# A change to a kernel

A Trainium2 kernel in Tile for eight cores. Each change is traced through the code before it is run; then its result is given, and at the end why.

## The inputs

From the reference program:

~~~python
kernel_name = 'mk_metaformer_d1_conv_nchw1024_r2_adc235'
~~~

The reference program's inputs, by name, type and shape, before any split over the cores:

~~~text
x: bfloat16 [4, 512, 24, 24]
L0_conv_global_token: bfloat16 [1, 1, 128]
L0_conv_in_proj_w: bfloat16 [512, 128]
L0_conv_conv_w: bfloat16 [256, 4]
L0_conv_conv_b: bfloat16 [256]
L0_conv_x_proj_w: bfloat16 [40, 256]
L0_conv_dt_proj_w: bfloat16 [256, 8]
L0_conv_dt_proj_b: bfloat16 [256]
L0_conv_A_log: bfloat16 [256, 16]
L0_conv_D: bfloat16 [256]
L0_conv_out_proj_w: bfloat16 [128, 256]
L0_ffn_memory_tokens: bfloat16 [256, 128, 512]
L0_ffn_memory_router: bfloat16 [512, 256]
~~~

## The kernel

This version passes the check below.

~~~python
import numpy as np
import concourse.bass as bass
from concourse import mybir
DT = mybir.dt
ACT = mybir.ActivationFunctionType
OP = mybir.AluOpType
F32, BF, F16, U32, I32 = DT.float32, DT.bfloat16, DT.float16, DT.uint32, DT.int32
UNITS = [384, 480, 480, 480, 480]
CHUNKS = [(0, 0, 384), (1, 0, 480), (2, 0, 480), (3, 0, 480), (4, 0, 288), (4, 288, 192)]
NST = 16
HW = 576
LOOK = 10
DVE_HC = set(range(92, 96))
LAG = 3
def input_shard_spec():
    batch = ("core_a", "core_b")
    return {
        "x": (batch, None, None, None),
        "L0_conv_dt_proj_w": ("hbm", None),
        "L0_conv_dt_proj_b": ("hbm",),
        "L0_conv_A_log": ("hbm", None),
        "L0_conv_D": ("hbm",),
        "L0_conv_out_proj_w": (None, "hbm"),
    }
def kernel(tc, ins, outs):
    nc = tc.nc
    x = ins["x"]
    out = outs[0]
    NU, NCH = len(UNITS), len(CHUNKS)
    ut0 = [sum(UNITS[:i]) for i in range(NU)]
    uhw0 = [t // 4 for t in ut0]
    unhw = [t // 4 for t in UNITS]
    cL = [c[2] for c in CHUNKS]
    nhw = [c // 4 for c in cL]
    hw0 = [sum(nhw[:i]) for i in range(NCH)]
    n8 = [n // 8 for n in nhw]
    groups = [list(range(8))]
    from contextlib import ExitStack
    es = ExitStack()
    with es:
        def sb(name, bufs=1):
            return es.enter_context(tc.tile_pool(name=name, bufs=bufs))
        cst = sb("cst")
        wk2 = sb("wk2", 2)
        wk3 = sb("wk3", 3)
        wk4 = sb("wk4", 4)
        whc = sb("whc", LAG + 3)
        ps = es.enter_context(tc.tile_pool(name="ps", bufs=1, space=bass.MemoryType.PSUM))
        psd = es.enter_context(tc.tile_pool(name="psd", bufs=3, space=bass.MemoryType.PSUM))
        def misc(shape, name):
            return ps.tile(shape, F32, name=name, tag="misc", bufs=4)
        def py_tile(shape):
            return ps.tile(shape, F32, name="py", tag="py", bufs=1)
        rcv0 = cst.tile([128, 8, 4], F32, name="rcv0")
        snd1 = [cst.tile([128, 8, 4 * n8[i]], BF, name=f"snd1_{i}") for i in range(NCH)]
        rcv1 = [cst.tile([128, 8, 4 * n8[i]], BF, name=f"rcv1_{i}") for i in range(NCH)]
        res = [cst.tile([128, 16, nhw[i]], BF, name=f"res_{i}") for i in range(NCH)]
        snd2 = [cst.tile([128, 16, n8[i]], BF, name=f"snd2_{i}") for i in range(NCH)]
        rcv3 = cst.tile([128, 8, 256], BF, name="rcv3")
        cdram = [nc.dram_tensor(f"c_scr{i}", [NST, UNITS[i]], BF) for i in range(NU)]
        shared = [rcv0[:], rcv3[:]] + [t[:] for t in rcv1] + [t[:] for t in res]
        cc = es.enter_context(tc.collective(replica_groups=groups, shared_outs=shared, sems=2 + 2 * NCH))
        s_e0, s_e3 = cc.sems[0], cc.sems[1]
        s_e1 = cc.sems[2:2 + NCH]
        s_e2 = cc.sems[2 + NCH:2 + 2 * NCH]
        es.enter_context(tc.manual_schedule())
        xv = x[0].rearrange("(c r) h w -> c r (h w)", r=4)
        xt = cst.tile([128, 4, HW], BF, name="xt")
        alog = cst.tile([128, NST], BF, name="alog")
        nc.scalar.dma_start(out=alog[:], in_=ins["L0_conv_A_log"][:, :])
        nc.sync.dma_start(out=xt[:, :, 0:unhw[0]], in_=xv[:, :, 0:unhw[0]])
        w_all = cst.tile([128, 4, 128], BF, name="w_all")
        nc.sync.dma_start(out=w_all[:], in_=ins["L0_conv_in_proj_w"][:, :].rearrange("(b e) d -> e b d", b=4))
        cw_all = cst.tile([128, 2, 4], BF, name="cw_all")
        nc.sync.dma_start(out=cw_all[:], in_=ins["L0_conv_conv_w"][:, :].rearrange("(b e) k -> e b k", b=2))
        nc.sync.dma_start(out=xt[:, :, unhw[0]:uhw0[2]], in_=xv[:, :, unhw[0]:uhw0[2]])
        cb_all = cst.tile([128, 2, 1], BF, name="cb_all")
        nc.sync.dma_start(out=cb_all[:], in_=ins["L0_conv_conv_b"][:].rearrange("(b e o) -> e b o", b=2, o=1))
        tok = cst.tile([128, 1], BF, name="tok")
        nc.sync.dma_start(out=tok[:], in_=ins["L0_conv_global_token"][0].rearrange("o d -> d o"))
        xw_all = cst.tile([40, 2, 128], BF, name="xw_all")
        nc.sync.dma_start(out=xw_all[:], in_=ins["L0_conv_x_proj_w"][:, :].rearrange("j (b e) -> j b e", b=2))
        dtw = cst.tile([128, 8], BF, name="dtw")
        nc.sync.dma_start(out=dtw[:], in_=ins["L0_conv_dt_proj_w"][:, :])
        dtb = cst.tile([128, 1], BF, name="dtb")
        nc.sync.dma_start(out=dtb[:], in_=ins["L0_conv_dt_proj_b"][:].unsqueeze(1))
        nc.sync.dma_start(out=xt[:, :, uhw0[2]:HW], in_=xv[:, :, uhw0[2]:HW])
        dD = cst.tile([128, 1], BF, name="dD")
        nc.sync.dma_start(out=dD[:], in_=ins["L0_conv_D"][:].unsqueeze(1))
        wo = cst.tile([128, 128], BF, name="wo")
        nc.sync.dma_start(out=wo[:], in_=ins["L0_conv_out_proj_w"][:, :])
        mk = np.ones((8, 128, 2), np.float32)
        for s in range(8):
            for ci in range(2):
                for j in range(n8[ci]):
                    if 1 <= hw0[ci] + s * n8[ci] + j <= 128:
                        mk[s, [b * n8[ci] + j for b in range(4)], ci] = 0.0
        rtr = cst.tile([128, 4, 256], BF, name="rtr")
        nc.sync.dma_start(out=rtr[:], in_=ins["L0_ffn_memory_router"][:, :].rearrange("(c r) m -> c r m", r=4))
        pid = nc.sync.partition_id()
        r64 = nc.sync.snap((pid % 2) * 64)
        lnmask = cst.tile([128, 2], F32, name="lnmask")
        nc.sync.dma_start(out=lnmask[:], in_=nc.inline_tensor(mk, "k_mk")[bass.ds(pid, 1)].rearrange("o k c -> (o k) c"))
        ident = cst.tile([128, 128], BF, name="ident")
        nc.gpsimd.memset(ident[:], 1.0)
        nc.gpsimd.affine_select(
            out=ident[:], in_=ident[:], pattern=[[-1, 128]], compare_op=OP.is_equal, fill=0.0, base=0, channel_multiplier=1
        )
        cM1 = cst.tile([128, 128], F16, name="cM1")
        nc.vector.memset(cM1[:], -1.0 / 512)
        cM1w = cst.tile([128, 512], F16, name="cM1w")
        nc.vector.memset(cM1w[:], 0.0)
        ones512 = cst.tile([128, 1], BF, name="ones512")
        nc.vector.memset(ones512[:], 1.0 / 512)
        vpid = nc.vector.partition_id()
        vhalf = nc.vector.snap(vpid % 2)
        vother = nc.vector.snap((vpid + 1) % 2)
        vbatch = nc.vector.snap(vpid // 2)
        xn = cst.tile([128, 4 + 2304], F16, name="xn")
        nc.vector.memset(xn[:, 0:3], 0.0)
        hst = cst.tile([128, NST, 484], BF, name="hst")
        dAr = cst.tile([128, LOOK + 2, 481], F32, name="dAr")
        nc.vector.memset(dAr[:, :, 0:1], 0.0)
        uT = [cst.tile([128, 2, 514], F16, name=f"u{k}") for k in range(3)]
        dtuT = [cst.tile([128, 514], BF, name=f"dtu{k}") for k in range(2)]
        pads = [cst.tile([128, 4, 4, 128], BF, name=f"pad{k}") for k in range(2)]
        nc.gpsimd.memset(pads[0][:], 0.0)
        for t_ in uT:
            nc.gpsimd.memset(t_[:, :, 480:514], 0.0)
        for t_ in dtuT:
            nc.gpsimd.memset(t_[:, 480:514], 0.0)
        cM0 = cst.tile([128, 128], F16, name="cM0")
        nc.vector.tensor_scalar(out=cM0[:], in0=ident[:], scalar1=-1.0 / 512, scalar2=None, op0=OP.add)
        id16 = cst.tile([128, 128], F32, name="id16")
        nc.vector.tensor_scalar(out=id16[:], in0=ident[:], scalar1=1.0 / 16, scalar2=None, op0=OP.mult)
        halfid = cst.tile([128, 128], BF, name="halfid")
        nc.vector.tensor_scalar(out=halfid[:], in0=ident[:], scalar1=0.5, scalar2=None, op0=OP.mult)
        mask64 = cst.tile([128, 64], BF, name="mask64")
        nc.vector.tensor_tensor(mask64[:], ident[:, 0:64], ident[:, 64:128], op=OP.add)
        m32 = cst.tile([128, 32], BF, name="m32")
        nc.vector.tensor_tensor(m32[:], mask64[:, 0:32], mask64[:, 32:64], op=OP.add)
        mask32 = cst.tile([128, 32, 16], BF, name="mask32")
        nc.vector.tensor_copy(mask32[:], m32[:].unsqueeze(2).to_broadcast([128, 32, 16]))
        nc.gpsimd.memset(pads[1][:], 0.0)
        onesf = cst.tile([128, 128], F32, name="onesf")
        nc.gpsimd.memset(onesf[:], 1.0 / 512)
        one1 = cst.tile([1, 64], F32, name="one1")
        nc.gpsimd.memset(one1[:], 1.0)
        warm = cst.tile([128, 1], F32, name="warm")
        nc.scalar.activation(warm[:], ones512[:], ACT.Exp)
        ex0 = cst.tile([128, NST], F32, name="ex0")
        nc.scalar.activation(ex0[:], alog[:], ACT.Exp)
        nc.scalar.activation(warm[:], ones512[:], ACT.Silu)
        def spin(k):
            pw = misc([128, 512], "spin")
            for _ in range(k):
                nc.tensor.matmul(pw[:], cM1[:], cM1w[:], start=True, stop=True)
        st = {}
        epsT = cst.tile([128, 1], F32, name="epsT")
        nc.gpsimd.memset(epsT[:], 1e-5)
        def rsqrt16_pool(v, c, n, nm, lead=2):
            a = wk3.tile([n, 1], F32, name=f"a_{nm}")
            y = wk3.tile([n, 3], F32, name=f"y_{nm}")
            b = wk3.tile([n, 2], F32, name=f"b_{nm}")
            nc.vector.tensor_scalar(out=a[:], in0=v, scalar1=(1e-6, 1e-5)[c], scalar2=None, op0=OP.add)
            yield lead
            nc.gpsimd.tensor_scalar(
                out=y[:, 0:1].bitcast(I32), in0=a[:].bitcast(I32), scalar1=-0.5, scalar2=float(0x5F3759DF), op0=OP.mult, op1=OP.add
            )
            yield 1
            for k, c_ in ((0, 3.0), (1, 12.0)):
                nc.gpsimd.tensor_scalar(out=b[:, k:k + 1], in0=y[:, k:k + 1], scalar1=y[:, k:k + 1], scalar2=a[:], op0=OP.mult, op1=OP.mult)
                yield 1
                nc.gpsimd.tensor_scalar(
                    out=y[:, k + 1:k + 2], in0=b[:, k:k + 1], scalar1=c_, scalar2=y[:, k:k + 1], op0=OP.subtract, op1=OP.mult
                )
                yield 1 + k
            return y[:, 2:3]
        def rsqrt16(v, eps, n, nm):
            a = wk3.tile([n, 1], F32, name=f"a_{nm}")
            y = wk3.tile([n, 3], F32, name=f"y_{nm}")
            b = wk3.tile([n, 2], F32, name=f"b_{nm}")
            nc.vector.tensor_scalar(out=a[:], in0=v, scalar1=eps, scalar2=None, op0=OP.add)
            yield 1
            nc.vector.tensor_scalar(
                out=y[:, 0:1].bitcast(I32), in0=a[:].bitcast(I32), scalar1=-0.5, scalar2=float(0x5F3759DF), op0=OP.mult, op1=OP.add
            )
            for k, c in ((0, 3.0), (1, 12.0)):
                yield 1
                nc.vector.scalar_tensor_tensor(out=b[:, k:k + 1], in0=y[:, k:k + 1], scalar=a[:], in1=y[:, k:k + 1], op0=OP.mult, op1=OP.mult)
                yield 1
                nc.vector.scalar_tensor_tensor(out=y[:, k + 1:k + 2], in0=b[:, k:k + 1], scalar=c, in1=y[:, k:k + 1], op0=OP.subtract, op1=OP.mult)
            return y[:, 2:3]
        def ln_in(j):
            n, h0_ = unhw[j], uhw0[j]
            pc = py_tile([128, 4, n]) if j == 1 else misc([128, 4, n], "pc")
            for r in range(4):
                for q in range(4):
                    nc.tensor.matmul(pc[:, r, :], (cM0 if q == r else cM1)[:], xt[:, q, h0_:h0_ + n], start=(q == 0), stop=(q == 3))
            yield 1
            sq = wk2.tile([128, 4, n], BF, name="sq")
            if j != 2:
                nc.scalar.activation(sq[:], pc[:], ACT.Square)
            if j > 1:
                pcs = wk2.tile([128, 4, n], F16, name="pcs")
                nc.scalar.activation(pcs[:], pc[:], ACT.Copy)
                pc = pcs
            if j == 2:
                yield 2
                nc.gpsimd.tensor_tensor(sq[:], pc[:], pc[:], op=OP.mult)
                yield 1
            yield 1
            pv = psd.tile([128, 1 + n], F32, name="pb") if j == 1 else misc([128, 1 + n], "pv")
            for r in range(4):
                nc.tensor.matmul(pv[0:n, 0:1], sq[:, r, :], ones512[:], start=(r == 0), stop=(r == 3))
            yield 2
            if j < 2:
                y = yield from rsqrt16(pv[0:n, 0:1], 1e-6, n, "in")
                yield 1
            else:
                y = yield from rsqrt16_pool(pv[0:n, 0:1], 0, n, "in", 1 if j < 4 else 2)
            if j > 1:
                pv = misc([128, 1 + n], "pvb")
            nc.tensor.matmul(pv[:, 1:1 + n], y.to_broadcast([n, 128]), id16[0:n, 0:n], start=True, stop=True)
            yield 1
            rsb = wk2.tile([128, n], F32, name="rsb")
            if j == 1:
                nc.vector.tensor_copy(rsb[:], pv[:, 1:1 + n])
            else:
                nc.scalar.activation(rsb[:], pv[:, 1:1 + n], ACT.Copy)
            yield 3 if j == 3 else 2
            xo = xn[:, 4 + ut0[j]:4 + ut0[j] + UNITS[j]].rearrange("p (h q w s) -> p q s h w", q=2, w=24, s=2)
            pcv = pc[:].rearrange("p (q s) (h w) -> p q s h w", q=2, w=24)
            rsv = rsb[:].rearrange("p (h w) -> p h w", w=24)
            for q in range(2):
                for s in range(2):
                    nc.vector.tensor_tensor(xo[:, q, s], pcv[:, q, s], rsv, op=OP.mult)
        def in_proj(j):
            L = UNITS[j]
            o = 1 if j == 0 else 0
            lo = 0 if j == 0 else ut0[j] + 1
            Lc = L + o
            u = uT[j % 3]
            st[j] = dict(u=u, o=o, Lc=Lc)
            pus = []
            for b in range(2):
                pu = misc([128, Lc], "pu")
                for k in range(4):
                    nc.tensor.matmul(pu[:], wk[:, b, k, :], xn[:, lo + k:lo + k + Lc], start=(k == 0), stop=(k == 3))
                    if k == 1 and j > 0:
                        yield 1
                pus.append(pu)
                yield 1
                if j > 0:
                    continue
                nc.scalar.activation(u[:, b, 0:Lc], pu[:], ACT.Silu, bias=cbf[:, b:b + 1])
            if j > 0:
                st["hold"] = True
                for b, pu in enumerate(pus):
                    nc.scalar.activation(u[:, b, 0:Lc], pu[:], ACT.Silu, bias=cbf[:, b:b + 1])
        def z_of(j):
            L = UNITS[j]
            pz = misc([128, L], "pz")
            nc.tensor.matmul(pz[:], wzT[:], xn[:, 4 + ut0[j]:4 + ut0[j] + L], start=True, stop=True)
            yield 1
            g = wk3.tile([128, L], BF, name="g")
            nc.scalar.activation(g[:], pz[:], ACT.Silu)
            st[j]["g"] = g
        def dt_of(j):
            u, Lc = st[j]["u"], st[j]["Lc"]
            pd = misc([128, Lc], "pd")
            for b in range(2):
                nc.tensor.matmul(pd[:], wdt[:, b, :], u[:, b, 0:Lc], start=(b == 0), stop=(b == 1))
            yield 1
            dtt = wk4.tile([128, Lc], F32, name="dtt")
            nc.scalar.activation(dtt[:], pd[:], ACT.Softplus, bias=dtbf[:])
            st[j]["dt"] = dtt
        def c_of(j, eng):
            L, u, o = UNITS[j], st[j]["u"], st[j]["o"]
            pC = misc([16, L], "pC")
            for b in range(2):
                nc.tensor.matmul(pC[:], xwT[:, b, 24:40], u[:, b, o:o + L], start=(b == 0), stop=(b == 1))
            yield 1
            cs_ = wk2.tile([16, L], BF, name="c_sb")
            if eng is nc.vector:
                eng.tensor_copy(cs_[:], pC[:])
            else:
                eng.activation(cs_[:], pC[:], ACT.Copy)
            nc.sync.dma_start(out=cdram[j][:, :], in_=cs_[:])
            crep = wk2.tile([128, NST, L], BF, name="crep")
            for k in range(4):
                nc.sync.dma_start(
                    out=crep[:, 4 * k:4 * k + 4, :].rearrange("p n t -> p (n t)"),
                    in_=cdram[j][4 * k:4 * k + 4, :].rearrange("n t -> (n t)").unsqueeze(0).to_broadcast([128, 4 * L]),
                )
            st[j]["crep"] = crep
        def b_of(j, eng):
            L, u, o = UNITS[j], st[j]["u"], st[j]["o"]
            nb = (L + 127) // 128
            pB = misc([128, nb, 16], "pB")
            for k in range(nb):
                cs = slice(o + 128 * k, o + 128 * k + 128)
                for b in range(2):
                    nc.tensor.matmul(pB[:, k, :], u[:, b, cs], xwT[:, b, 8:24], start=(b == 0), stop=(b == 1))
            yield 1
            bT = wk2.tile([128, nb, 16], BF, name="bT")
            if eng is nc.vector:
                eng.tensor_copy(bT[:], pB[:])
            else:
                eng.activation(bT[:], pB[:], ACT.Copy)
            yield 3 if j > 1 else 2
            Bd = wk2.tile([128, nb, 32, 16], BF, name="Bd")
            st[j]["Bd"] = Bd
            for k in range(0, nb, 2):
                kk = min(2, nb - k)
                nc.vector.tensor_tensor(
                    Bd[:, k:k + kk],
                    mask32[:].unsqueeze(1).to_broadcast([128, kk, 32, 16]),
                    bT[:, k:k + kk, :].unsqueeze(2).to_broadcast([128, kk, 32, 16]),
                    op=OP.mult,
                )
                yield 1
        def dtu_of(j, eng):
            L, u, o, Lc, dtt = UNITS[j], st[j]["u"], st[j]["o"], st[j]["Lc"], st[j]["dt"]
            nb = (L + 127) // 128
            dtu = dtuT[j % 2]
            eng.tensor_tensor(dtu[:, 0:Lc], dtt[:], u[:, 0, 0:Lc], op=OP.mult)
            yield 1
            pad = pads[j % 2]
            halves = (nc.vector, nc.scalar) if j == 0 else (nc.scalar,)
            pTs = []
            for e_ in halves:
                pT = misc([128, nb, 128], "pT")
                for k in range(nb):
                    nc.tensor.matmul(pT[:, k, :], dtu[:, o + 128 * k:o + 128 * k + 128], ident[:], start=True, stop=True)
                pTs.append(pT)
            yield 1
            for a in range(4):
                rows = slice(32 * a, 32 * a + 32)
                e_, pT = halves[a % len(halves)], pTs[a % len(halves)]
                if e_ is nc.scalar:
                    nc.scalar.activation(pad[rows, 0:nb, a, :], pT[rows], ACT.Copy)
                else:
                    e_.tensor_copy(pad[rows, 0:nb, a, :], pT[rows])
            st[j]["pad"] = pad
            st["lim"] = None
        dAs, pbs, hcs = {}, {}, {}
        def decay(g):
            i, n = divmod(g, NST)
            j, off, L = CHUNKS[i]
            o = st[j]["o"] + off
            dA = dAr[:, g % (LOOK + 2), 0:L + 1]
            nc.scalar.activation(dA[:, 1:L + 1], st[j]["dt"][:, o:o + L], ACT.Exp, scale=Aneg[:, n:n + 1])
            dAs[g] = dA
        def inject(g):
            i, n = divmod(g, NST)
            j, off, L = CHUNKS[i]
            pb = psd.tile([128, 1 + L], F32, name="pb")
            pad, Bd = st[j]["pad"], st[j]["Bd"]
            for q in range(L // 32):
                k, a = divmod(q + off // 32, 4)
                nc.tensor.matmul(pb[:, 1 + 32 * q:33 + 32 * q], pad[:, k, a, :], Bd[:, k, :, n], start=True, stop=True)
            nc.tensor.matmul(pb[:, 0:1], ident[:], st["h"][n], start=True, stop=True)
            pbs[g] = pb
        def scan(g):
            i, n = divmod(g, NST)
            j, off, L = CHUNKS[i]
            nc.vector.tensor_tensor_scan(hst[:, n, 1:L + 2], dAs.pop(g), pbs.pop(g)[:], 0.0, op0=OP.mult, op1=OP.add)
            h = hst[:, n, 2:L + 2]
            st["h"][n] = hst[:, n, L + 1:L + 2]
            hc = whc.tile([128, L], BF, name="hc")
            eng = nc.vector if g in DVE_HC else nc.gpsimd
            eng.tensor_tensor(hc[:], h, st[j]["crep"][:, n, off:off + L], op=OP.mult)
            hcs[g] = hc
        def readout(g):
            i, n = divmod(g, NST)
            j, off, L = CHUNKS[i]
            if n == 0:
                st["py", i] = py_tile([128, L])
                o = st[j]["o"] + off
                nc.tensor.matmul(st["py", i][:], diagD[:], st[j]["u"][:, 0, o:o + L], start=True, stop=False)
            nc.tensor.matmul(st["py", i][:], ident[:], hcs.pop(g)[:], start=False, stop=(n == NST - 1))
        def finish_chunk(i):
            j, off, L = CHUNKS[i]
            n = nhw[i]
            yg = wk2.tile([128, L], BF, name="yg")
            nc.vector.tensor_tensor(yg[:], st["py", i][:], st[j]["g"][:, off:off + L], op=OP.mult)
            yield 1
            po = misc([128, 4, n], "po")
            ygv = yg[:].rearrange("p (h q w s) -> p q s h w", q=2, w=24, s=2)
            for r in range(4):
                nc.tensor.matmul(po[:, r, :], woT[:], ygv[:, r // 2, r % 2], start=True, stop=False)
                nc.tensor.matmul(po[:, r, :], halfid[:], xt[:, r, hw0[i]:hw0[i] + n], start=False, stop=True)
            yield 1
            pov = po[:].rearrange("p r (s j) -> p s r j", s=8)
            nc.scalar.activation(snd1[i][:].rearrange("p s (r j) -> p s r j", r=4), pov, ACT.Copy)
            yield 1
            inc = cc.remote_dma_broadcast_einops(rcv1[i][:], snd1[i][:], remote_sem=s_e1[i], rearrange="R p S f -> S p R f")
            if i == 0:
                e0 = cst.tile([128, 4], F32, name="e0")
                nc.scalar.activation(e0[:], po[:, :, 0], ACT.Copy)
                yield 1
                inc0 = cc.remote_dma_broadcast_einops(rcv0[:], e0[:], remote_sem=s_e0, repeat="R p f -> S p R f")
            yield 4 if i == 4 else 3
            cc.wait_inc(s_e1[i], inc, acquire=[rcv1[i][:]])
            if i == 0:
                cc.wait_inc(s_e0, inc0, acquire=[rcv0[:]])
            m = n8[i]
            k = 4 * m
            last = i == NCH - 1
            rv = rcv1[i][:].rearrange("p (b e) f -> p b e f", e=2)
            if last:
                t = wk2.tile([128, 4, k], BF, name="t2")
                nc.vector.tensor_tensor(t[:], rv[:, :, 0], rv[:, :, 1], op=OP.add)
            def centered():
                pc = misc([128, 4, 4, m], "pc2")
                if last:
                    for r in range(4):
                        for q in range(4):
                            nc.tensor.matmul(
                                pc[:, r], (cM0 if q == r else cM1)[:], t[:, :, q * m:(q + 1) * m], start=(q == 0), stop=(q == 3)
                            )
                    return pc[:].rearrange("p r b j -> p r (b j)")
                for r in range(4):
                    for q in range(4):
                        for e in range(2):
                            nc.tensor.matmul(
                                pc[:, r], (cM0 if q == r else cM1)[:], rv[:, :, e, q * m:(q + 1) * m],
                                start=(q == 0 and e == 0), stop=(q == 3 and e == 1),
                            )
                    if r == 1 and i < 3:
                        yield 1
                return pc[:].rearrange("p r b j -> p r (b j)")
            pc = yield from centered()
            yield 1
            sq = wk2.tile([128, 4, k], BF, name="sq2")
            nc.scalar.activation(sq[:], pc, ACT.Square)
            yield 1 if i > 3 else 2
            pv = misc([128, 1 + k], "pv2")
            for r in range(4):
                if i > 3:
                    nc.tensor.matmul(pv[:, 1:1 + k], ones512[:].to_broadcast([128, 128]), sq[:, r], start=(r == 0), stop=(r == 3))
                else:
                    nc.tensor.matmul(pv[0:k, 0:1], sq[:, r], ones512[:], start=(r == 0), stop=(r == 3))
            yield 1
            if i > 3:
                rs = wk2.tile([128, k], F32, name="rsb2")
                sd = wk2.tile([128, k], F32, name="sd")
                nc.scalar.activation(sd[:], pv[:, 1:1 + k], ACT.Sqrt, bias=epsT[:])
                yield 1
                nc.vector.reciprocal(rs[:], sd[:])
            elif i > 2:
                y = yield from rsqrt16(pv[0:k, 0:1], 1e-5, k, "out")
            else:
                y = yield from rsqrt16_pool(pv[0:k, 0:1], 1, k, "out")
            if i < 2:
                ym = wk2.tile([k, 1], F32, name="ym")
                nc.gpsimd.tensor_tensor(ym[:], y, lnmask[0:k, i:i + 1], op=OP.mult)
                y = ym[:]
                yield 1
            if i < 4:
                pc = yield from centered()
                pv = misc([128, 1 + k], "pvb2")
            if i < 4:
                nc.tensor.matmul(pv[:, 1:1 + k], y.to_broadcast([k, 128]), id16[0:k, 0:k], start=True, stop=True)
                yield 1
                rs = wk2.tile([128, k], F32, name="rsb2")
                nc.scalar.activation(rs[:], pv[:, 1:1 + k], ACT.Copy)
            yield 1 if i > 3 else 2
            ln = wk2.tile([128, 4, 4, m], BF, name="ln2")
            nc.vector.tensor_tensor(
                ln[:].rearrange("p r b j -> p r (b j)"),
                pc,
                rs[:].unsqueeze(1).to_broadcast([128, 4, k]),
                op=OP.mult,
            )
            yield 1
            lnv = ln[:].rearrange("p r b j -> p b r j")
            if last:
                tv = t[:].rearrange("p b (r j) -> p b r j", r=4)
                nc.vector.tensor_tensor(snd2[i][:].rearrange("p (b r) j -> p b r j", r=4), lnv, tv, op=OP.add)
            else:
                while i == NCH - 2 and g < total + LAG + 2:
                    yield 1
                pS = misc([128, 4, 4 * m], "pS")
                nc.tensor.matmul(pS[:], ident[:], rv[:, :, 0], start=True, stop=False)
                nc.tensor.matmul(pS[:], ident[:], rv[:, :, 1], start=False, stop=False)
                nc.tensor.matmul(pS[:].rearrange("p b (r j) -> p b r j", r=4), ident[:], lnv, start=False, stop=True)
                yield 1
                nc.scalar.activation(snd2[i][:].rearrange("p (b r) j -> p b (r j)", r=4), pS[:], ACT.Copy)
                yield 1
            inc = 0
            for q in range(2):
                a = slice(8 * q, 8 * q + 8)
                inc += cc.remote_dma_broadcast_einops(
                    res[i][:, a, :].rearrange("p a (s j) -> p a s j", s=8), snd2[i][:, a, :], remote_sem=s_e2[i],
                    repeat="R p a j -> S p a R j",
                )
            yield 4
            cc.wait_inc(s_e2[i], inc, acquire=[res[i][:]])
            if i >= 2:
                yield from store(i)
        ov = out.rearrange("b (c r) h w -> c b r (h w)", r=4)
        def store_one(i, b):
            (nc.scalar if i == NCH - 1 and b % 2 else nc.sync).dma_start(
                out=ov[:, b, :, hw0[i]:hw0[i] + nhw[i]], in_=res[i][:, 4 * b:4 * b + 4, :]
            )
        def store(i):
            for b in range(4):
                store_one(i, b)
            yield 0
        def router():
            own = rcv0[:].rearrange("p (b e) r -> p b e r", e=2)[:, bass.ds(vbatch, 1)]
            t0 = cst.tile([128, 4], F32, name="t0")
            nc.vector.tensor_tensor(t0[:], own[:, 0, 0], own[:, 0, 1], op=OP.add)
            yield 4
            pm = misc([128, 4], "pm")
            nc.tensor.matmul(pm[:, 0:4], onesf[:], t0[:], start=True, stop=True)
            yield 4
            mean = cst.tile([128, 1], F32, name="mean")
            nc.vector.reduce_sum(mean[:], pm[:], axis=mybir.AxisListType.X)
            yield 1
            xc = cst.tile([128, 4], F32, name="xc0")
            nc.vector.tensor_scalar(out=xc[:], in0=t0[:], scalar1=mean[:], scalar2=None, op0=OP.subtract)
            yield 1
            sq = cst.tile([128, 4], F32, name="sq0")
            nc.vector.tensor_tensor(sq[:], xc[:], xc[:], op=OP.mult)
            yield 1
            pv = misc([128, 4], "pv0")
            nc.tensor.matmul(pv[:], onesf[:], sq[:], start=True, stop=True)
            yield 4
            var = cst.tile([128, 1], F32, name="var0")
            nc.vector.reduce_sum(var[:], pv[:], axis=mybir.AxisListType.X)
            yield 1
            rstd = yield from rsqrt16_pool(var[:], 1, 128, "r")
            yield 6
            x0 = cst.tile([128, 4], F32, name="x0")
            nc.vector.tensor_scalar(out=x0[:], in0=xc[:], scalar1=rstd, scalar2=1.0 / 16, op0=OP.mult, op1=OP.mult)
            yield 1
            xh = cst.tile([128, 4], BF, name="xh")
            nc.vector.tensor_copy(xh[:], x0[:])
            yield 1
            xl = cst.tile([128, 4], BF, name="xl")
            nc.vector.tensor_tensor(xl[:], x0[:], xh[:], op=OP.subtract)
            yield 1
            yield 3
            psc = misc([1, 256], "psc")
            k = 0
            for v in (xh, xl):
                for r in range(4):
                    nc.tensor.matmul(psc[:], v[:, r:r + 1], rtr[:, r, :], start=(k == 0), stop=(k == 7))
                    k += 1
            yield 7
            sc = cst.tile([1, 256], F32, name="sc")
            nc.vector.tensor_copy(sc[:], psc[:])
            yield 1
            top = cst.tile([1, 8], F32, name="top")
            idx = cst.tile([1, 8], U32, name="idx")
            nc.vector.max(top[:], sc[:])
            yield 1
            nc.vector.max_index(idx[:], top[:], sc[:])
            yield 1
            mem = cst.tile([128, 4, 512], BF, name="mem")
            mt = ins["L0_ffn_memory_tokens"]
            for k in range(8):
                v = nc.sync.value_load(idx[0:1, k:k + 1], min_val=0, max_val=255)
                nc.sync.dma_start(
                    out=mem[64 * (k % 2):64 * (k % 2) + 64, k // 2, :],
                    in_=mt[bass.ds(v, 1), bass.ds(r64, 64), :].rearrange("o t d -> (o t) d"),
                )
            st["mem"] = mem
            nm = cst.tile([1, 1], F32, name="nm")
            nc.vector.tensor_scalar(out=nm[:], in0=top[:, 0:1], scalar1=-1.0, scalar2=None, op0=OP.mult)
            yield 1
            ex = cst.tile([1, 8], F32, name="ex")
            nc.scalar.activation(ex[:], top[:], ACT.Exp, bias=nm[:])
            yield 2
            sm = cst.tile([1, 1], F32, name="sm")
            nc.vector.reduce_sum(sm[:], ex[:], axis=mybir.AxisListType.X)
            yield 1
            rc = cst.tile([1, 1], F32, name="rc")
            nc.vector.reciprocal(rc[:], sm[:])
            yield 1
            wts = cst.tile([1, 2, 4], F32, name="wts")
            nc.vector.tensor_scalar(
                out=wts[:].rearrange("p e k -> p k e"), in0=ex[:].rearrange("p (k e) -> p k e", e=2), scalar1=rc[:], scalar2=None, op0=OP.mult
            )
            yield 1
            pw = misc([128, 4], "pwt")
            nc.tensor.matmul(pw[0:64, :], one1[:], wts[:, 0, :], start=True, stop=True)
            nc.tensor.matmul(pw[64:128, :], one1[:], wts[:, 1, :], start=True, stop=True)
            yield 4
            wcol = cst.tile([128, 4], F32, name="wcol")
            nc.vector.tensor_copy(wcol[:], pw[:])
            yield 1
            st["wcol"] = wcol
        def combine():
            mem, wcol = st["mem"], st["wcol"]
            wd = cst.tile([128, 4, 64], BF, name="wd")
            for k in range(4):
                nc.vector.tensor_scalar(out=wd[:, k, :], in0=mask64, scalar1=wcol[:, k:k + 1], scalar2=None, op0=OP.mult)
            yield 1
            pm = misc([128, 4, 64], "pmem")
            for r in range(4):
                for k in range(4):
                    nc.tensor.matmul(
                        pm[:, r, :], mem[:, k, :].rearrange("p (c r) -> p r c", r=4)[:, r], wd[:, k, :], start=(k == 0), stop=(k == 3)
                    )
            cm = cst.tile([128, 256], BF, name="cm")
            nc.scalar.activation(cm[:], pm[:].rearrange("p r t -> p (r t)"), ACT.Copy)
            yield 1
            inc = cc.remote_dma_broadcast_einops(rcv3[:], cm[:], remote_sem=s_e3, repeat="R p f -> S p R f")
            yield 6
            cc.wait_inc(s_e3, inc, acquire=[rcv3[:]])
            yield 1
            for i in range(2):
                yield from add_memory(i)
        def add_memory(i):
            lo, hi = max(1, hw0[i]), min(129, hw0[i] + nhw[i])
            for b in range(4):
                dst = res[i][:, 4 * b:4 * b + 4, lo - hw0[i]:hi - hw0[i]]
                pM = misc([128, 4, hi - lo], "pM")
                for e in range(2):
                    a, z = max(lo, 1 + 64 * e), min(hi, 65 + 64 * e)
                    if a >= z:
                        continue
                    src = rcv3[:, 2 * b + e, :].rearrange("p (r t) -> p r t", r=4)[:, :, a - 1 - 64 * e:z - 1 - 64 * e]
                    nc.tensor.matmul(pM[:, :, a - lo:z - lo], ident[:], dst[:, :, a - lo:z - lo], start=True, stop=False)
                    nc.tensor.matmul(pM[:, :, a - lo:z - lo], ident[:], src, start=False, stop=True)
                yield 1
                nc.scalar.activation(dst, pM[:], ACT.Copy)
                store_one(i, b)
                yield 1
        def run(gen):
            for _ in gen:
                pass
        def step(gen, k=1):
            for _ in range(k):
                next(gen, None)
        spin(5)
        ln0 = ln_in(0)
        step(ln0, 2)
        spin(1)
        step(ln0)
        cwf = cst.tile([128, 2, 4], F32, name="cwf")
        wp = cst.tile([128, 2, 128], BF, name="wp")
        cbf = cst.tile([128, 2], F32, name="cbf")
        xwp = cst.tile([40, 2, 128], BF, name="xwp")
        wz = cst.tile([128, 128], BF, name="wz")
        order = ((0, vhalf), (1, vother))
        for s, v in order:
            nc.vector.tensor_copy(cwf[:, s:s + 1, :], cw_all[:, bass.ds(v, 1), :])
        diag = cst.tile([128, 2, 4, 128], BF, name="diag")
        def cdiag(s, k):
            nc.vector.tensor_scalar(out=diag[:, s, k, :], in0=ident[:], scalar1=cwf[:, s, k:k + 1], scalar2=None, op0=OP.mult)
        nc.vector.tensor_copy(wp[:, 0:1, :], w_all[:, bass.ds(vhalf, 1), :])
        for k in range(4):
            cdiag(0, k)
        wk = cst.tile([128, 2, 4, 128], F16, name="wk")
        def fold(s):
            pw = misc([128, 512], "pw")
            nc.tensor.matmul(pw[:], wp[:, s, :], diag[:, s].rearrange("p k e -> p (k e)"), start=True, stop=True)
            yield 1
            nc.scalar.activation(wk[:, s].rearrange("p k e -> p (k e)"), pw[:], ACT.Copy)
        run(fold(0))
        ln1 = ln_in(1)
        step(ln1)
        nc.vector.tensor_copy(wp[:, 1:2, :], w_all[:, bass.ds(vother, 1), :])
        for k in range(4):
            step(ln0)
            cdiag(1, k)
        step(ln1)
        fold1 = fold(1)
        step(fold1)
        step(ln0)
        for s, v in order:
            nc.vector.tensor_copy(cbf[:, s:s + 1].unsqueeze(2), cb_all[:, bass.ds(v, 1), :])
        step(ln0, 2)
        step(ln1)
        nc.vector.tensor_copy(xn[:, 3:4], tok[:])
        for s, v in order:
            nc.vector.tensor_copy(xwp[:, s:s + 1, :], xw_all[:, bass.ds(v, 1), :])
        step(ln0)
        run(fold1)
        px = misc([128, 512], "px")
        for s in range(2):
            nc.tensor.matmul(px[:, 40 * s:40 * s + 40], xwp[:, s, :], ident[0:40, 0:40], start=True, stop=True)
        nc.tensor.matmul(px[0:8, 128:256], dtw[:], ident[:], start=True, stop=True)
        spin(2)
        run(ln0)
        proj = in_proj(0)
        step(proj)
        step(ln1)
        xwT = cst.tile([128, 2, 40], BF, name="xwT")
        nc.vector.tensor_copy(xwT[:], px[:, 0:80].rearrange("p (a b) -> p a b", a=2))
        step(ln1)
        dtwT = cst.tile([8, 128], BF, name="dtwT")
        nc.vector.tensor_copy(dtwT[:], px[0:8, 128:256])
        step(ln1)
        dtbf = cst.tile([128, 1], F32, name="dtbf")
        nc.vector.tensor_copy(dtbf[:], dtb[:])
        step(ln1)
        Aneg = cst.tile([128, NST], F32, name="Aneg")
        nc.vector.tensor_scalar(out=Aneg[:], in0=ex0[:], scalar1=-1.0, scalar2=None, op0=OP.mult)
        step(ln1)
        Df = cst.tile([128, 1], F32, name="Df")
        diagD = cst.tile([128, 128], BF, name="diagD")
        wzT = cst.tile([128, 128], BF, name="wzT")
        woT = cst.tile([128, 128], BF, name="woT")
        nc.vector.tensor_copy(Df[:], dD[:])
        step(ln1)
        nc.vector.tensor_copy(wz[:].unsqueeze(1), w_all[:, bass.ds(vhalf + 2, 1), :])
        nc.vector.tensor_scalar(out=diagD[:], in0=ident[:], scalar1=Df[:], scalar2=None, op0=OP.mult)
        step(proj)
        pdw = misc([128, 512], "pdw")
        for s in range(2):
            nc.tensor.matmul(pdw[:, 128 * s:128 * s + 128], xwp[0:8, s, :], dtwT[:], start=True, stop=True)
        wdt = cst.tile([128, 2, 128], F16, name="wdt")
        nc.vector.tensor_copy(wdt[:], pdw[:, 0:256].rearrange("p (a b) -> p a b", a=2))
        step(ln1)
        run(ln1)
        run(proj)
        nc.scalar.activation(warm[:], ones512[:], ACT.Softplus)
        run(dt_of(0))
        bgen = b_of(0, nc.vector)
        step(bgen)
        run(c_of(0, nc.vector))
        step(bgen)
        pg = misc([128, 16], "pg")
        for b in range(2):
            nc.tensor.matmul(
                pg[:], st[0]["u"][:, b, 0:1].to_broadcast([128, 128]), xwT[:, b, 8:24], start=(b == 0), stop=(b == 1)
            )
        nc.scalar.activation(warm[:], ones512[:], ACT.Exp)
        pu1 = in_proj(1)
        step(pu1, 2)
        step(bgen)
        dgen = dtu_of(0, nc.vector)
        step(dgen, 2)
        run(bgen)
        dg = cst.tile([128, 1], F32, name="dg")
        nc.vector.tensor_copy(dg[:], dtuT[0][:, 0:1])
        decay(0)
        run(dgen)
        h0 = cst.tile([128, 16], BF, name="h0")
        nc.vector.tensor_scalar(out=h0[:], in0=pg[:], scalar1=dg[:], scalar2=None, op0=OP.mult)
        st["h"] = [h0[:, n:n + 1] for n in range(NST)]
        def late_weights():
            pt = misc([128, 512], "pt")
            nc.tensor.matmul(pt[:, 0:128], wz[:], ident[:], start=True, stop=True)
            nc.tensor.matmul(pt[:, 128:256], wo[:], ident[:], start=True, stop=True)
            yield 1
            step(pu1)
            yield 1
            nc.scalar.activation(wzT[:], pt[:, 0:128], ACT.Copy)
            yield 1
            nc.scalar.activation(woT[:], pt[:, 128:256], ACT.Copy)
        total = NST * NCH
        due = []
        def fast(gen, k):
            i = 0
            for d in gen:
                i += d
                if i >= k:
                    yield i // k
                    i %= k
        def at(g, gen):
            due.append([g, gen])
        def unit(j):
            if j == 1:
                step(pu1)
                yield 1
                run(pu1)
                yield from z_of(0)
                nc.scalar.activation(warm[:], ones512[:], ACT.Softplus)
                yield 4
                bg = b_of(1, nc.scalar)
                step(bg, 2)
                at(g + 3, bg)
                cg = c_of(1, nc.vector)
                step(cg)
                at(g + 2, cg)
                yield from dt_of(1)
                st["hold"], st["lim"] = False, NST
                at(g + 2, dtu_of(1, nc.vector))
                return
            yield from in_proj(j)
            yield 1
            for q in ((1,), (2, 3), (4,))[j - 2]:
                yield from z_of(q)
            yield from dt_of(j)
            st["hold"] = False
            at(g, b_of(j, nc.scalar))
            at(g + (j > 1), c_of(j, nc.scalar))
            at(g + 1 + (j > 1), dtu_of(j, nc.gpsimd if j > 1 else nc.vector))
        at(0, late_weights())
        at(3, unit(1))
        for j in range(2, NU):
            b = NST * (j - 2)
            at((0, 13, b - 8)[j - 2], ln_in(j))
            at((17, 29, b + 11)[j - 2], unit(j))
        at(30, fast(router(), 3))
        at(54, combine())
        for i in range(NCH):
            at(NST * (i + 1) + LAG + (i < NCH - 1), finish_chunk(i))
        nxt = 1
        def emit_decays(k):
            nonlocal nxt
            while k and nxt < (st.get("lim") or total) and nxt <= g + LOOK and not st.get("hold") and "dt" in st.get(CHUNKS[nxt // NST][0], {}):
                decay(nxt)
                nxt += 1
                k -= 1
        g = 0
        emit_decays(2)
        inject(0)
        inject(1)
        while g < total + LAG or due:
            for d in list(due):
                while d[0] <= g:
                    k = next(d[1], None)
                    if k is None:
                        due.remove(d)
                        break
                    d[0] += k
            emit_decays(3 if g < 3 else 2 if g < 6 or nxt - g < 6 else 1)
            if g + 2 < total:
                inject(g + 2)
            if nxt == total and "sqrt" not in st:
                st["sqrt"] = True
                nc.scalar.activation(warm[:], ones512[:], ACT.Sqrt)
            if g < total:
                scan(g)
            if 0 <= g - LAG < total:
                readout(g - LAG)
            g += 1
~~~

## The check

Each version is built for the chip and then run in the instruction-level simulator with its race detector on. The run must end, and the outputs must be finite and agree with the reference within bounds. A version can fail by a data race, a semaphore race, a deadlock, NaN or inf, wrong values, a read of memory that it has not written, or a refusal by the build. The simulator fills memory that was never written with NaN and refuses most reads of bytes that still belong to an earlier tile. Tile gives a tile its slot at its first write; tiles of one tag take their slots in the order in which the code first writes them, while other ready work may be reordered; a deadlock over slots is found when the kernel is built.

## Change 1, to the kernel above

~~~diff
--- before.py
+++ after.py
@@ -401,7 +401,7 @@
                 nc.scalar.activation(e0[:], po[:, :, 0], ACT.Copy)
                 yield 1
                 inc0 = cc.remote_dma_broadcast_einops(rcv0[:], e0[:], remote_sem=s_e0, repeat="R p f -> S p R f")
-            yield 4 if i == 4 else 3
+            yield 4 if i == 4 else 7 if i == 1 else 3
             cc.wait_inc(s_e1[i], inc, acquire=[rcv1[i][:]])
             if i == 0:
                 cc.wait_inc(s_e0, inc0, acquire=[rcv0[:]])
~~~

### Trace

1. The diff has one hunk, in `finish_chunk`. The pause between the first broadcast and `cc.wait_inc(s_e1[i], ...)` becomes 7 steps for i == 1 and stays 4 for i == 4 and 3 otherwise. No shape, tag, semaphore or operand changes. Everything chunk 1 emits after that yield moves 4 values of `g` later: `rcv1[1]`, `misc` tiles, `snd2[1]`, and the `s_e2[1]` wait that acquires `res[1]`.

2. The schedule is manual, so the emission position of chunk 1 matters. `at(NST * (i + 1) + LAG + (i < NCH - 1), finish_chunk(i))` gives 32 + 3 + 1 = 36. From there: yg at 36, po at 37, `snd1` copy at 38, broadcast at 39, then the wait on `s_e1[1]` at 46 (formerly 42).

3. Continuing: `centered()` yields once because i < 3 (47), then `yield 1` (48), where the Square is emitted. `yield 2` puts pv2 at 50; one yield gives 51. `rsqrt16_pool` with lead 2 yields 2, 1, 1, 1, 1, 2, a total of 8, returning at 59. `ym` is made at 59 and yields to 60. The second `centered()` runs 60 to 61, and pvb2 is written at 61. rs is at 62, ln at 64, pS at 65, and the `snd2` copy at 66.

4. Both `s_e2[1]` broadcasts are emitted at 67. `yield 4` leads to `cc.wait_inc(s_e2[i], inc, acquire=[res[i][:]])` at g = 71. Before the change that wait was at 67.

5. Could the shift of the `misc` ring (4 slots) make a slot cycle? At 46, pu0 and pu1 of `unit(4)` are held until 47, and pc2 is added. In the later window, pc2 is written at 60 and last read by ln at 64. Other arrivals are pvb2 at 61, chunk 2's pv2 at 62 and combine's pM at 63. The next pM comes at 65, after ln. The ring is filled by four tiles, with pc2's last reader emitted before a fifth, so this window closes. The sq2, rsb2 and ln2 tiles of chunk 2 follow chunk 1's in the same sequence.

6. Does the late `s_e1[1]` wait harm its buffer? `rcv1[1]` has its own tile and semaphore, and its first reader is `centered()`, after the wait. `snd1[1]` is likewise never reused. This closes.

7. Who else reads `res[1]`? Chunk 1 has no `store` (`if i >= 2`). `combine()` does the work: `for i in range(2): yield from add_memory(i)`. It starts at 54: wd at 54, pm and cm at 55, broadcast at 56, `yield 6` to the `s_e3` wait at 62, then `yield 1` to 63.

8. `add_memory(0)` has four b trips of two yields each: pM at 63, 65, 67 and 69, with the last yield ending at 71. So `add_memory(1)`, b = 0, emits its first matmul at g = 71. There `hw0[1]` = 96, lo = 96, hi = 129, and `dst = res[1][:, 0:4, 0:33]`. The line `nc.tensor.matmul(pM[:, :, a - lo:z - lo], ident[:], dst[...], start=True, stop=False)` reads it.

9. Both events fall at g = 71, so which is emitted first? The loop is `for d in list(due)`, in insertion order. `at(54, combine())` stands before the `for i in range(NCH): at(..., finish_chunk(i))` loop, and removals keep the order. Combine therefore goes first, and the TensorE read of `res[1]` precedes the acquire of `res[1]` on `s_e2[1]`.

10. Does anything else order that read after the remote writes? The combine's earlier wait is on `s_e3`, covering `rcv3` only. The `s_e2[0]` wait covers `res[0]`. `res[1]` has no local writer before this read, and the remote DMA's bytes count as landed only at the full semaphore count; the Trainium skill's page on DMA makes that completion semaphore the only ordering for its data. The b = 0 read at 71 is thus unordered with peers' writes. Trips b = 1 to 3, from 73, and the ScalarE write of `dst` at 72 follow the acquire.

11. In the old timing, 67 against 71, the acquire came four steps earlier, so the read was covered. Now a definite unordered remote-write/local-read pair exists on every core. Whether the bytes happen to land in time only decides if stale NaN is also read; the missing edge is there on every schedule. The forecast is a data race on `res[1]`, with an unwritten read as the second possibility.

Verdict before the run: it fails with a data race (chance of passing: 5 in 100).

### Result

The version failed with a data race.

~~~text
concourse.bass_interp.WorkerRaceCondition: Worker process crashed during simulation: 1 (exit code 1), 2 (exit code 1), 3 (exit code 1), 4 (exit code 1), 5 (exit code 1), 6 (exit code 1), 7 (exit code 1), 8 (exit code 1)
Worker 1 raised bass_rust.RaceCondition: Multi-core race on res_1_129: prior op issued by core 0, current op issued by core 0 (detected on core 0)
READ(res_1_129) without proper synchronization with prior op WRITE(res_1_129) that updates collective_9_88 to 2, but this READ only waited on collective_9_88 >= 0.
Prior Instruction I-2710 :  PL RemoteDMABroadcastHostgenTriggerAnt wait:S[Activation_88]>=153 out=[dt.bfloat16@res_1_129_set:[[1920, 128], [1, 960]]] in=[dt.bfloat16@snd2_1_135_set:[[240, 128], [1, 120]]] contiguous_bytes=30 remote_sem=110 remote_sem_name=collective_9_88 local_sem_update=SyncUpdate(sync_type='semaphore', id=115, ant_name='DMAHOSTGEN0_88', update_mode='sem-add-imm', update_value=16, update_reg=None) src_stride_d=0 src_stride_i=262144 src_stride_j=30 dst_stride_s=30 dst_stride_i=262144 dst_stride_j=240 dim_i=128 dim_j=8 dst_shared=False cce=0 cce_dtype=0 replica_group_size=8 por [cut]
Current Instruction I-2803 :  PE Matmult wait:S[DMAHOSTGEN0_88]>=48 out=[dt.float32@pM_2802_set:[[132, 128], [1, 132]]] in=[dt.bfloat16@res_1_129_set:[[1920, 128], [120, 4], [1, 33]], dt.bfloat16@ident_176_set:[[128, 128], [1, 128]]] start_tensor_calc=True stop_tensor_calc=False tile_size=(128, 128) tile_position=(0, 0) ldweights=False  update:S[PE_88]++1 layer=timed_kernel
Prior Instruction Traceback:
File "kernel.py", line 820, in kernel
k = next(d[1], None)
File "kernel.py", line 495, in finish_chunk
inc += cc.remote_dma_broadcast_einops(
~~~

## Trying a fix

Steps 8 to 10 found it: I-2710 is chunk 1's push from `snd2_1_135`, I-2803 the `pM` matmul reading `res_1_129` before its declaration, hence `collective_9_88 >= 0`. The acquire must precede g = 71; shortening only its last pause keeps the 7-step pause and moves no instruction.

~~~diff
--- before.py
+++ after.py
@@ -497,5 +497,5 @@
                     repeat="R p a j -> S p a R j",
                 )
-            yield 4
+            yield 3 if i == 1 else 4
             cc.wait_inc(s_e2[i], inc, acquire=[res[i][:]])
             if i >= 2:
~~~

The broadcasts stay at 67 and the declaration falls at 70, so every read of `res[1]` from 71 waits for the pushes. It executes nothing by itself, and chunk 1 emits nothing afterwards, so the `misc` ring is unchanged. TensorE now waits at 71, but each core's send depends only on work emitted by 67, so no cycle appears. `res[0]` is acquired at 52, before 63. The remaining risk is a fault that the first one hid. Chance of passing: 93 in 100.

The patched version passed the check.

The run confirms that declaring the count at 70, ahead of the first read at 71, closes the race; the patched version was not run on a chip. It cures the fault and keeps the 7-step pause. It gives up one position between the pushes and their declaration, and TensorE may stand at 71 until they land. "The acquire must precede g = 71" is too strong: a read emitted after it would also do.

## Why change 1 failed

Of this core's reads and writes of the acquired buffer, `wait_inc` orders only the later ones. Before the change its place at 67 covered the read at 71; no other edge did. On a chip the harm is possible as well: the 33 columns span three senders' 15-column slices, and the Trainium skill's page on DMA takes only the full count as proof of landing. Not run on a chip.

The trace in hindsight. Step 9 decided it, and its order of emission holds. Step 10 leaves out the wait on `DMAHOSTGEN0_88`, visible only in the message; it counts this core's own sends, not what has arrived, and does not restore the order. Its "no local writer before this read" is too strong: this core's own broadcast at 67 also writes its `res[1]`, and the message names that write. The conclusion, that only the `s_e2[1]` count orders the read, stands.

The result settles step 11's race. Its second possibility, reading unwritten bytes, rests on the same missing edge and was not reported. The patched version supplies that edge.

To carry over. When a pause in a hand-scheduled generator changes, count the new position of each `wait_inc` against the first read or write that uses the arrived data of its acquired buffer, in every generator, and settle a tie by the order in `due`.
